# A change to a kernel

A Trainium2 kernel in Tile for eight cores. Each change is traced through the code before it is run; then its result is given, and at the end why.

## The inputs

From the reference program:

~~~python
kernel_name = 'mk_early_fusion_d1_tok_img1024_r4_7d7561'
~~~

The reference program's inputs, by name, type and shape, before any split over the cores:

~~~text
x: bfloat16 [32, 3, 224, 224]
txt: bfloat16 [32, 128, 256]
L0_tok_W_embed: bfloat16 [768, 256]
L0_tok_b_embed: bfloat16 [256]
L0_tok_pos_embed: bfloat16 [1, 196, 256]
L0_attn_Wq: bfloat16 [8, 32, 32]
L0_attn_Wk: bfloat16 [8, 32, 32]
L0_attn_Wv: bfloat16 [8, 32, 32]
L0_attn_W1: bfloat16 [256, 256]
L0_attn_W2: bfloat16 [256, 256]
L0_attn_gn_w: bfloat16 [256]
L0_attn_gn_b: bfloat16 [256]
L0_ffn_gate_w: bfloat16 [8, 256]
L0_ffn_w1: bfloat16 [8, 256, 1024]
L0_ffn_w2: bfloat16 [8, 1024, 256]
~~~

## The kernel

This version passes the check below.

~~~python
import ml_dtypes
import numpy as np
from concourse import bass, mybir
BF = mybir.dt.bfloat16
F32 = mybir.dt.float32
I32 = mybir.dt.int32
ALU = mybir.AluOpType
ACTF = mybir.ActivationFunctionType
AX = mybir.AxisListType
T = 108
NTOK = 324
K_SLOTS = 81
D = 256
E = 8
LN_EPS = 1e-5
GROUPS = [[0, 1], [2, 3]]
START = [0.0, 2.0, 30.0, 32.0]
WIN = 6
LEAD = 1.2
C_ID, C_BD, C_QG, C_KG, C_IOTA, C_MASK, C_SEL = 0, 128, 256, 904, 1552, 1876, 2524
C_END = 2740
I_TOK, I_HI, I_OR, I_LO, I_END = 0, 3, 51, 99, 180
def input_shard_spec():
    eight = ("core_a", "core_b", "hbm")
    return {"x": (eight, None, None, None), "txt": (eight, None, None)}
def _constants():
    heads = 8
    lin = np.linspace(np.log(1.0 / 512.0), np.log(1.0 / 32.0), heads)
    gam = (1.0 - np.exp(lin)).astype(np.float32).astype(np.float64)
    c = np.zeros((128, C_END), np.float64)
    c[:, C_ID : C_ID + 128] = np.eye(128)
    q = np.arange(128)
    c[:, C_BD : C_BD + 128] = (q[:, None] // 32) == (q[None, :] // 32)
    tok = np.arange(NTOK)
    for hf in range(2):
        h = hf * 4 + q // 32
        c[:, C_QG + hf * NTOK : C_QG + (hf + 1) * NTOK] = gam[h][:, None] ** tok[None, :]
        c[:, C_KG + hf * NTOK : C_KG + (hf + 1) * NTOK] = gam[h][:, None] ** -tok[None, :].astype(np.float64)
    c[:, C_IOTA : C_IOTA + NTOK] = tok[None, :] - 162
    slot = np.arange(E * K_SLOTS)
    c[:, C_MASK : C_MASK + E * K_SLOTS] = (q[:, None] % E) == (slot[None, :] // K_SLOTS)
    for i in range(2):
        c[8 * i : 8 * i + 8, C_SEL + i * T : C_SEL + (i + 1) * T] = 1.0
    return c.astype(np.float32).astype(ml_dtypes.bfloat16)
def _int_constants():
    c = np.zeros((T, I_END), np.int32)
    tok = np.arange(T)[:, None] + T * np.arange(3)[None, :]
    c[:, I_TOK : I_TOK + 3] = (tok - 162).astype(np.float32).view(np.int32)
    c[:, I_HI : I_HI + 48] = ~0x1FF
    c[:, I_OR : I_OR + 48] = np.repeat(511 - tok, 16, axis=1)
    c[:, I_LO : I_LO + K_SLOTS] = 0x1FF
    return c
def bcast(ap, dim, n):
    a = ap.unsqueeze(dim)
    shape = list(a.shape)
    shape[dim] = n
    return a.broadcast_to(shape)
def backwards(ap):
    (ps, pn), (s, n) = ap.ap
    return bass.AP(ap.tensor, ap.offset + s * (n - 1), [[ps, pn], [-s, n]])
def kernel(tc, ins, outs):
    nc = tc.nc
    out = outs[0]
    x, txt = ins["x"], ins["txt"]
    const_dram = nc.inline_tensor(_constants(), name="consts")
    iconst_dram = nc.inline_tensor(_int_constants(), name="iconsts")
    ident32_dram = nc.inline_tensor(np.eye(128, dtype=np.float32), name="ident32")
    V, A, P, G = nc.vector, nc.scalar, nc.tensor, nc.gpsimd
    from contextlib import ExitStack
    with ExitStack() as st:
        cp = st.enter_context(tc.sbuf_pool(name="cp", bufs=1))
        wk = st.enter_context(tc.sbuf_pool(name="wk", bufs=2))
        gp = st.enter_context(tc.sbuf_pool(name="gp", bufs=2))
        sm = st.enter_context(tc.sbuf_pool(name="sm", bufs=3))
        pp = st.enter_context(tc.psum_pool(name="pp", bufs=8))
        def bank(dt=F32):
            return pp.tile([128, 512 if dt == F32 else 1024], dt, tag="bank", name="bank")
        con = cp.tile([128, C_END], BF, name="con")
        wemb = cp.tile([96, 8, D], BF, name="wemb")
        xs = [None] * 4
        hs = [None] * 4
        def load_x(b):
            t = wk.tile([96, 3136 + 640], BF, name="xt", tag="xt")
            G.memset(t[:, 3136:], 0.0)
            for gi in range(2):
                for c in range(3):
                    w = 224 - 8 * gi
                    dst = t[48 * gi + 16 * c : 48 * gi + 16 * c + 16, 0:3136].rearrange("p (y w) -> p y w", y=14)
                    src = x[b, c, :, 8 * gi :].rearrange("(y p) w -> p y w", p=16)
                    nc.sync.dma_start(out=dst[:, :, 0:w], in_=src)
            xs[b] = t
        def load_txt(b):
            h = cp.tile([T, 3, D], BF, name=f"h{b}")
            nc.sync.dma_start(out=h[88:108, 1], in_=txt[b, 0:20, :])
            nc.sync.dma_start(out=h[:, 2], in_=txt[b, 20:128, :])
            hs[b] = h
        we = ins["L0_tok_W_embed"].rearrange("(cp g i) e -> g cp i e", g=2, i=8)
        for gi in range(2):
            nc.scalar.dma_start(out=wemb[48 * gi : 48 * gi + 48], in_=we[gi])
        load_x(0)
        pos = cp.tile([T, 2, D], BF, name="pos")
        pe = ins["L0_tok_pos_embed"]
        nc.scalar.dma_start(out=pos[:, 0], in_=pe[0, 0:T, :])
        nc.scalar.dma_start(out=pos[0:88, 1], in_=pe[0, T:196, :])
        nc.scalar.dma_start(out=con[:], in_=const_dram[:, :])
        bemb = cp.tile([T, D], BF, name="bemb")
        G.dma_start(out=bemb[:], in_=ins["L0_tok_b_embed"][:].unsqueeze(0).broadcast_to([T, D]))
        V.tensor_add(pos[:, 0], pos[:, 0], bemb[:])
        V.tensor_add(pos[0:88, 1], pos[0:88, 1], bemb[0:88])
        def load_w(name, src, shape, q):
            t = cp.tile(shape, BF, name=name)
            q.dma_start(out=t[:], in_=src)
            return t
        qkv = []
        for nm in ("Wq", "Wk", "Wv"):
            qkv.append(
                load_w(nm, ins["L0_attn_" + nm].rearrange("(f h) d e -> (h d) f e", f=2), [128, 2, 32], G)
            )
        wq, wkk, wv = qkv
        w1g = load_w("w1g", ins["L0_attn_W1"].rearrange("(f p) e -> p f e", p=128), [128, 2, D], G)
        w2f = load_w("w2f", ins["L0_attn_W2"].rearrange("(f p) e -> p f e", p=128), [128, 2, D], G)
        gate8 = load_w("gate8", ins["L0_ffn_gate_w"][:, :], [E, D], G)
        gn16 = cp.tile([128, 2, 2], BF, name="gn16")
        G.dma_start(out=gn16[:, 0], in_=ins["L0_attn_gn_w"].rearrange("(f p) -> p f", p=128))
        G.dma_start(out=gn16[:, 1], in_=ins["L0_attn_gn_b"].rearrange("(f p) -> p f", p=128))
        ident32 = cp.tile([128, 128], F32, name="ident32")
        G.dma_start(out=ident32[:], in_=ident32_dram[:, :])
        icon = cp.tile([T, I_END], I32, name="icon")
        G.dma_start(out=icon[:], in_=iconst_dram[:, :])
        mhalf = cp.tile([T, 8], F32, name="mhalf")
        G.memset(mhalf[:], -0.5)
        ebase = cp.tile([T, 24], F32, name="ebase")
        G.memset(ebase[:], float(np.float32(np.e)))
        topws = []
        for i in range(2):
            t = cp.tile([48, 162], F32, name=f"topw{i}")
            G.memset(t[:], 0.0)
            topws.append(t)
        gn = cp.tile([128, 2, 2], F32, name="gn")
        G.tensor_scalar(gn[:], gn16[:], 2.0, None, op0=ALU.mult)
        w2g = cp.tile([128, 2, D], BF, name="w2g")
        V.tensor_scalar(w2g[:], w2f[:], 0.5, None, op0=ALU.mult)
        load_txt(0)
        load_x(1)
        load_txt(1)
        w1s = cp.tile([128, E, 2, 1024], BF, name="w1s")
        w2s = cp.tile([128, E, 8, D], BF, name="w2s")
        def load_expert(e):
            nc.sync.dma_start(out=w1s[:, e], in_=ins["L0_ffn_w1"][e].rearrange("(f p) n -> p f n", p=128))
            nc.sync.dma_start(out=w2s[:, e], in_=ins["L0_ffn_w2"][e].rearrange("(f p) n -> p f n", p=128))
        ident = con[:, C_ID : C_ID + 128]
        bd = con[:, C_BD : C_BD + 128]
        iota = con[0:T, C_IOTA : C_IOTA + NTOK]
        qgam = con[:, C_QG : C_QG + 2 * NTOK].rearrange("p (f n) -> p f n", f=2)
        kgam = con[:, C_KG : C_KG + 2 * NTOK].rearrange("p (f n) -> p f n", f=2)
        wT = cp.tile([32, 2, 2, 128], BF, name="wT")
        ps = bank(BF)
        for i, w in enumerate((wq, wkk)):
            for f in range(2):
                P.transpose(ps[0:32, (i * 2 + f) * 128 : (i * 2 + f + 1) * 128], w[:, f, :], ident)
        V.tensor_copy(wT[:].rearrange("p a b c -> p (a b c)"), ps[0:32, 0:512])
        abd = cp.tile([128, 2, 128], BF, name="abd")
        ps = bank()
        for f in range(2):
            P.matmul(ps[:, f * 128 : (f + 1) * 128], lhsT=wT[:, 0, f], rhs=wT[:, 1, f], start=True, stop=True)
        V.tensor_mul(abd[:], ps[:, 0:256].rearrange("p (f n) -> p f n", f=2), bcast(bd, 1, 2))
        vsum = cp.tile([128, 2], F32, name="vsum")
        V.tensor_reduce(vsum[:], wv[:], axis=AX.X, op=ALU.add)
        V.tensor_scalar_mul(vsum[:], vsum[:], 1.0 / 32.0)
        wvc = cp.tile([128, 2, 32], BF, name="wvc")
        V.tensor_sub(wvc[:], wv[:], bcast(vsum[:], 2, 32))
        wvbd = cp.tile([128, 2, 128], BF, name="wvbd")
        for f in range(2):
            V.tensor_mul(
                wvbd[:, f].rearrange("p (h e) -> p h e", h=4),
                bd.rearrange("p (h e) -> p h e", h=4),
                bcast(wvc[:, f], 1, 4),
            )
        gwT = cp.tile([128, 2, E], BF, name="gwT")
        ps = bank(BF)
        for f in range(2):
            P.transpose(ps[:, f * 8 : f * 8 + 8], gate8[:, f * 128 : (f + 1) * 128], ident[0:E, 0:E])
        V.tensor_copy(gwT[:].rearrange("p f e -> p (f e)"), ps[:, 0:16])
        def featmajor(tag):
            t = wk.tile([128, 2, 344], BF, name=tag, tag=tag)
            G.memset(t[:, :, NTOK:], 0.0)
            return t
        def transposed(src):
            t = featmajor("xT")
            ps = bank(BF)
            for f in range(2):
                for c in range(3):
                    P.transpose(
                        ps[:, f * NTOK + c * T : f * NTOK + (c + 1) * T],
                        src[:, c, f * 128 : (f + 1) * 128],
                        ident[0:T, 0:T],
                    )
            A.copy(t[:, :, 0:NTOK], ps[:, 0 : 2 * NTOK].rearrange("p (f n) -> p f n", f=2))
            return t
        def layernorm(src, dst):
            stt = sm.tile([T, 3, 6], F32, name="bnst", tag="bnst")
            mv = sm.tile([T, 3, 2], F32, name="mv", tag="mv")
            rstd = sm.tile([T, 3], F32, name="rstd", tag="rstd")
            for c in (2, 0, 1):
                V.bn_stats(stt[:, c], src[:, c])
            for c in (2, 0, 1):
                V.bn_aggr(mv[:, c], stt[:, c])
            G.tensor_scalar(rstd[:], mv[:, :, 1], LN_EPS, None, op0=ALU.add)
            G.tensor_tensor(rstd[:], rstd[:], mhalf[:, 0:3], op=ALU.pow)
            yield 2.8
            for c in range(3):
                V.tensor_scalar(
                    dst[:, c], src[:, c], mv[:, c, 0:1], rstd[:, c : c + 1], op0=ALU.subtract, op1=ALU.mult
                )
            yield 1.0
        att = {}
        def attention(b):
            xt, h = xs[b], hs[b]
            ps = bank()
            for c in range(2):
                for i in range(8):
                    o = 16 * T * c + i
                    P.matmul(
                        ps[:, c * D : (c + 1) * D],
                        lhsT=xt[:, o : o + 16 * 127 + 1 : 16],
                        rhs=wemb[:, i],
                        start=i == 0,
                        stop=False,
                    )
                n = T if c == 0 else 88
                P.matmul(ps[:, c * D : (c + 1) * D], lhsT=ident[0:n], rhs=pos[0:n, c], start=False, stop=True)
            A.copy(h[:, 0], ps[0:T, 0:D])
            V.tensor_copy(h[0:88, 1], ps[0:88, D : 2 * D])
            yield 3.0
            xn = wk.tile([T, 3, D], BF, name="xn", tag="xn")
            yield from layernorm(h, xn)
            xT = transposed(xn)
            yield 1.5
            xq = wk.tile([128, 2, NTOK], BF, name="xq", tag="xq", bufs=1)
            V.tensor_mul(xq[:], xT[:, :, 0:NTOK], qgam)
            xk = featmajor("xk")
            G.tensor_tensor(xk[:, :, 0:NTOK], xT[:, :, 0:NTOK], kgam, op=ALU.mult)
            qT = featmajor("qT")
            for f in range(2):
                ps = bank()
                P.matmul(ps[:, 0:NTOK], lhsT=abd[:, f], rhs=xq[:, f], start=True, stop=True)
                A.copy(qT[:, f, 0:NTOK], ps[:, 0:NTOK])
            yield 0.8
            v = wk.tile([T, 3, D], BF, name="v", tag="v")
            for cs in ((0, 1), (2,)):
                ps = bank()
                for c in cs:
                    for f in range(2):
                        P.matmul(
                            ps[:, (c % 2) * D + f * 128 : (c % 2) * D + (f + 1) * 128],
                            lhsT=xk[:, f, c * T : c * T + 128],
                            rhs=wvbd[:, f],
                            start=True,
                            stop=True,
                        )
                n = len(cs)
                if n == 2:
                    A.copy(v[:, 0:2].rearrange("p c d -> p (c d)"), ps[0:T, :])
                else:
                    V.tensor_copy(v[:, 2], ps[0:T, 0:D])
            yield 0.6
            pT = wk.tile([T, 24 * T + 20], BF, name="pT", tag="pT")
            G.memset(pT[:, 24 * T :], 0.0)
            def blk(r, c, f):
                return (r * 6 + c * 2 + f) * T
            for cs in ((0, 1), (2,)):
                pss = [bank() for _ in range(4)]
                for ci, c in enumerate(cs):
                    for f in range(2):
                        for r in range(4):
                            P.matmul(
                                pss[r][:, (ci * 2 + f) * T : (ci * 2 + f + 1) * T],
                                lhsT=xT[32 * r : 32 * r + 32, f, c * T : c * T + 128],
                                rhs=qT[32 * r : 32 * r + 32, f, c * T : (c + 1) * T],
                                start=True,
                                stop=True,
                                tile_position=(32 * r, 0),
                            )
                nblk = 2 * len(cs)
                for r in range(4):
                    dst = pT[:, blk(r, cs[0], 0) : blk(r, cs[0], 0) + nblk * T]
                    A.copy(dst, pss[r][0:T, 0 : nblk * T])
                    d3 = dst.rearrange("p (k n) -> p k n", k=nblk)
                    G.affine_select(
                        d3, d3, [[0, nblk], [1, T]], ALU.is_ge, 0.0, base=0, channel_multiplier=-1
                    )
                yield 0.8
            th = wk.tile([128, 2, NTOK], BF, name="th", tag="th", bufs=1)
            sl = wk.tile([128, 2, NTOK], BF, name="sl", tag="sl")
            for f in range(2):
                ps = bank()
                for kf in range(2):
                    P.matmul(
                        ps[:, 0:NTOK],
                        lhsT=w1g[:, kf, f * 128 : (f + 1) * 128],
                        rhs=xT[:, kf, 0:NTOK],
                        start=kf == 0,
                        stop=kf == 1,
                    )
                A.activation(th[:, f], ps[:, 0:NTOK], ACTF.Tanh, scale=0.5)
                V.scalar_tensor_tensor(sl[:, f], th[:, f], 1.0, ps[:, 0:NTOK], op0=ALU.add, op1=ALU.mult)
            sbd = wk.tile([128, 2, 2, 128], BF, name="sbd", tag="sbd")
            pst = bank()
            for f in range(2):
                for s in range(2):
                    for c in range(s + 1):
                        P.matmul(
                            pst[:, (f * 2 + s) * 128 : (f * 2 + s + 1) * 128],
                            lhsT=xn[:, c, f * 128 : (f + 1) * 128],
                            rhs=v[:, c, f * 128 : (f + 1) * 128],
                            start=c == 0,
                            stop=c == s,
                        )
            V.tensor_mul(
                sbd[:].rearrange("p a b n -> p (a b) n"), pst[:].rearrange("p (k n) -> p k n", k=4), bcast(bd, 1, 4)
            )
            yield 2.5
            rc = wk.tile([T, 3 * D], BF, name="rc", tag="rc")
            sq = wk.tile([T, 3 * D], BF, name="sq", tag="sq", bufs=1)
            for cs in ((0, 1), (2,)):
                ret = bank()
                for c in cs:
                    for f in range(2):
                        o = (c % 2) * D + f * 128
                        if c:
                            P.matmul(
                                ret[:, o : o + 128],
                                lhsT=qT[:, f, c * T : c * T + 128],
                                rhs=sbd[:, f, c - 1],
                                start=True,
                                stop=False,
                                skip_group_check=True,
                            )
                        for r in range(4):
                            p0 = blk(r, c, f)
                            P.matmul(
                                ret[:, o + 32 * r : o + 32 * r + 32],
                                lhsT=pT[:, p0 : p0 + 128],
                                rhs=v[:, c, f * 128 + 32 * r : f * 128 + 32 * r + 32],
                                start=c == 0,
                                stop=True,
                                skip_group_check=True,
                            )
                n = len(cs) * D
                A.activation(sq[:, cs[0] * D : cs[0] * D + n], ret[0:T, 0:n], ACTF.Square)
                A.copy(rc[:, cs[0] * D : cs[0] * D + n], ret[0:T, 0:n])
            yield 2.2
            ss = sm.tile([T, 24], F32, name="ss", tag="ss")
            V.tensor_reduce(ss[:], sq[:].rearrange("p (k n) -> p k n", n=32), axis=AX.X, op=ALU.add)
            yield 0.9
            V.tensor_scalar(ss[:], ss[:], 1.0 / 32.0, LN_EPS, op0=ALU.mult, op1=ALU.add)
            yield 0.25
            rs = sm.tile([T, 24], F32, name="rs", tag="rs")
            tmp = sm.tile([T, 24], F32, name="rtmp", tag="rtmp")
            V.tensor_scalar(rs[:].bitcast(I32), ss[:].bitcast(I32), -0.5, 1597463007.0, op0=ALU.mult, op1=ALU.add)
            yield 0.25
            for _ in range(2):
                V.tensor_mul(tmp[:], rs[:], rs[:])
                yield 0.25
                V.scalar_tensor_tensor(tmp[:], tmp[:], -0.5, ss[:], op0=ALU.mult, op1=ALU.mult)
                yield 0.25
                V.scalar_tensor_tensor(rs[:], tmp[:], 1.5, rs[:], op0=ALU.add, op1=ALU.mult)
                yield 0.25
            rn = wk.tile([T, 3, D], BF, name="rn", tag="rn", bufs=1)
            V.tensor_mul(
                rn[:].rearrange("p c (h n) -> p (c h) n", n=32),
                rc[:].rearrange("p (k n) -> p k n", n=32),
                bcast(rs[:], 2, 32),
            )
            yield 1.0
            oT = featmajor("oT")
            prt = bank(BF)
            rT = wk.tile([128, 2, NTOK], BF, name="rT", tag="rT", bufs=1)
            for f in range(2):
                for c in range(3):
                    P.transpose(
                        prt[:, f * NTOK + c * T : f * NTOK + (c + 1) * T],
                        rn[:, c, f * 128 : (f + 1) * 128],
                        ident[0:T, 0:T],
                    )
                A.activation(
                    rT[:, f], prt[:, f * NTOK : (f + 1) * NTOK], ACTF.Identity,
                    bias=gn[:, 1, f : f + 1], scale=gn[:, 0, f : f + 1],
                )
                V.tensor_tensor(oT[:, f, 0:NTOK], sl[:, f], rT[:, f], op=ALU.add)
            yield 2.0
            for cs in ((0, 1), (2,)):
                ph = bank()
                for c in cs:
                    o = (c % 2) * D
                    P.matmul(ph[:, o : o + D], lhsT=ident[0:T], rhs=h[:, c], start=True, stop=False)
                    for f in range(2):
                        P.matmul(
                            ph[:, o : o + D], lhsT=oT[:, f, c * T : c * T + 128], rhs=w2g[:, f],
                            start=False, stop=f == 1,
                        )
                n = len(cs)
                if n == 2:
                    A.copy(h[:, 0:2].rearrange("p c d -> p (c d)"), ph[0:T, :])
                else:
                    V.tensor_copy(h[:, 2], ph[0:T, 0:D])
            yield 2.0
            xn2 = gp.tile([T, 3, D], BF, name="xn2", tag="xn2", bufs=3)
            yield from layernorm(h, xn2)
            xT2 = transposed(xn2)
            yield 1.5
            pz = bank()
            for c in range(3):
                for f in range(2):
                    P.matmul(
                        pz[:, c * E : (c + 1) * E],
                        lhsT=xT2[:, f, c * T : c * T + 128],
                        rhs=gwT[:, f],
                        start=f == 0,
                        stop=f == 1,
                    )
            z = pz[0:T, 0:24].rearrange("p (c e) -> p c e", e=E)
            mx = sm.tile([T, 3], F32, name="mx", tag="mx")
            V.tensor_reduce(mx[:], z, axis=AX.X, op=ALU.max)
            zz = sm.tile([T, 3, E], F32, name="zz", tag="zz", bufs=4)
            V.tensor_sub(zz[:], z, bcast(mx[:], 2, E))
            zf = zz[:].rearrange("p c e -> p (c e)")
            G.tensor_tensor(zf, ebase[:], zf, op=ALU.pow)
            yield 5.5
            V.tensor_reduce(mx[:], zz[:], axis=AX.X, op=ALU.add)
            yield 0.25
            V.reciprocal(mx[:], mx[:])
            yield 0.25
            V.tensor_mul(zz[:], zz[:], bcast(mx[:], 2, E))
            yield 0.25
            V.tensor_scalar(zf, zf, 1e-30, None, op0=ALU.max)
            yield 0.25
            att[b] = (xn2, zz)
        dis = {}
        def route(gi):
            g = GROUPS[gi]
            n = len(g) * E
            key = sm.tile([T, 3, n], F32, name="key", tag="key", bufs=2)
            for i, b in enumerate(g):
                V.tensor_tensor(
                    key[:, :, i * E : (i + 1) * E].bitcast(I32),
                    att[b][1][:].bitcast(I32),
                    icon[:, I_HI : I_HI + 24].rearrange("p (c e) -> p c e", e=E),
                    op=ALU.bitwise_and,
                )
            yield 0.25
            V.tensor_tensor(
                key[:].bitcast(I32),
                key[:].bitcast(I32),
                icon[:, I_OR : I_OR + 48].rearrange("p (c e) -> p c e", c=3)[:, :, 0:n],
                op=ALU.bitwise_or,
            )
            yield 0.3
            ps = bank()
            for c in range(3):
                P.transpose(ps[0:n, c * T : (c + 1) * T], key[:, c], ident32[0:T, 0:T])
            w = topws[gi % 2]
            A.copy(w[0:n], ps[0:n, 0:162])
            V.tensor_copy(w[32 : 32 + n], ps[0:n, 162:NTOK])
            yield 1.5
            m = gp.tile([48, 88], F32, name="m", tag="m")
            for r in range(11):
                m8 = m[:, 8 * r : 8 * r + 8]
                V.max(m8, w[:])
                yield 0.4
                if r < 10:
                    V.match_replace(w[:], m8, w[:], -1.0)
                    yield 0.4
            rb = gp.tile([16, K_SLOTS], F32, name="rb", tag="rb")
            V.tensor_copy(rb[0:n], backwards(m[32 : 32 + n, 0:K_SLOTS]))
            yield 0.3
            V.tensor_tensor(rb[0:n], rb[0:n], m[0:n, 0:K_SLOTS], op=ALU.max)
            yield 0.3
            lo = gp.tile([16, 2, K_SLOTS], I32, name="lo", tag="lo")
            V.tensor_tensor(lo[0:n, 0], rb[0:n].bitcast(I32), icon[0:n, I_LO : I_LO + K_SLOTS], op=ALU.bitwise_and)
            V.tensor_tensor(
                lo[0:n, 1],
                rb[0:n].bitcast(I32),
                bcast(icon[0:n, I_HI : I_HI + 1], 1, K_SLOTS).squeeze(2),
                op=ALU.bitwise_and,
            )
            yield 0.3
            gib = gp.tile([16, 2, K_SLOTS], BF, name="gib", tag="gib")
            V.tensor_scalar(gib[0:n, 0], lo[0:n, 0], -1.0, 349.0, op0=ALU.mult, op1=ALU.add)
            V.tensor_copy(gib[0:n, 1], lo[0:n, 1].bitcast(F32))
            yield 0.3
            zt = gp.tile([16, 2, E * K_SLOTS], BF, name="zt", tag="zt", bufs=1)
            for k in range(2):
                V.tensor_tensor(
                    zt[0:n, k].rearrange("p (e j) -> p e j", e=E),
                    bcast(gib[0:n, k], 1, E),
                    con[0:n, C_MASK : C_MASK + E * K_SLOTS].rearrange("p (e j) -> p e j", e=E),
                    op=ALU.mult,
                )
            yield 0.6
            for i, b in enumerate(g):
                xn2 = att[b][0]
                sel = con[0:n, C_SEL + i * T : C_SEL + (i + 1) * T]
                ib = gp.tile([T, E * K_SLOTS], BF, name="ib", tag="ib", bufs=1)
                for a in range(2):
                    ps = bank()
                    P.matmul(ps[0:T, 0:324], lhsT=sel, rhs=zt[0:n, 0, a * 324 : (a + 1) * 324], start=True, stop=True)
                    A.copy(ib[:, a * 324 : (a + 1) * 324], ps[0:T, 0:324])
                ps = bank()
                for k in range(2):
                    for w6 in range(WIN):
                        o = k * WIN + w6
                        P.matmul(
                            ps[0:T, o : o + 1], lhsT=zt[0:n, k, w6 * T : (w6 + 1) * T], rhs=sel[:, 0:1],
                            start=True, stop=True,
                        )
                col = gp.tile([T, 2 * WIN], F32, name="col", tag="col")
                V.tensor_copy(col[:], ps[0:T, 0 : 2 * WIN])
                yield 1.3
                s = gp.tile([T, 3, E * K_SLOTS], BF, name="onehot", tag="onehot", bufs=1)
                for c in range(3):
                    V.tensor_scalar(
                        s[:, c], ib[:], icon[:, I_TOK + c : I_TOK + c + 1].bitcast(F32), None, op0=ALU.is_equal
                    )
                yield 1.0
                gt = gp.tile([T, WIN * NTOK + 20], BF, name="gt", tag="gt", bufs=3)
                G.memset(gt[:, WIN * NTOK :], 0.0)
                xin = gp.tile([128, 2, E, K_SLOTS], BF, name="xin", tag="xin", bufs=3)
                for a in range(2):
                    for f in range(2):
                        ps = bank()
                        for c in range(3):
                            P.matmul(
                                ps[:, 0:324],
                                lhsT=xn2[:, c, f * 128 : (f + 1) * 128],
                                rhs=s[:, c, a * 324 : (a + 1) * 324],
                                start=c == 0,
                                stop=c == 2,
                            )
                        A.copy(xin[:, f, a * 4 : a * 4 + 4].rearrange("p e j -> p (e j)"), ps[:, 0:324])
                        yield 0.4
                dis[b] = (gt, xin)
                for w6 in range(WIN):
                    V.tensor_scalar(
                        gt[:, w6 * NTOK : (w6 + 1) * NTOK], iota, col[:, w6 : w6 + 1], col[:, WIN + w6 : WIN + w6 + 1],
                        op0=ALU.is_equal, op1=ALU.mult,
                    )
                    yield 0.1
        def ffn(b):
            gt, xin = dis[b]
            h2 = hs[b]
            y = gp.tile([T, WIN, D], BF, name="y", tag="y", bufs=1)
            yT = gp.tile([128, 2, E * K_SLOTS + 20], BF, name="yT", tag="yT")
            G.memset(yT[:, :, E * K_SLOTS :], 0.0)
            def up(e, hT, q):
                ps = bank()
                for k in range(4):
                    fo = q * 4 + k
                    for f in range(2):
                        P.matmul(
                            ps[:, k * K_SLOTS : (k + 1) * K_SLOTS],
                            lhsT=w1s[:, e, f, fo * 128 : (fo + 1) * 128],
                            rhs=xin[:, f, e],
                            start=f == 0,
                            stop=f == 1,
                        )
                A.activation(hT[:, q * 4 * K_SLOTS : (q + 1) * 4 * K_SLOTS], ps[:, 0 : 4 * K_SLOTS], ACTF.Gelu)
            def down(e, hT):
                ps = bank()
                for f in range(2):
                    for fo in range(8):
                        P.matmul(
                            ps[:, f * K_SLOTS : (f + 1) * K_SLOTS],
                            lhsT=w2s[:, e, fo, f * 128 : (f + 1) * 128],
                            rhs=hT[:, fo * K_SLOTS : (fo + 1) * K_SLOTS],
                            start=fo == 0,
                            stop=fo == 7,
                        )
                A.copy(
                    yT[:, :, e * K_SLOTS : (e + 1) * K_SLOTS],
                    ps[:, 0 : 2 * K_SLOTS].rearrange("p (f j) -> p f j", f=2),
                )
            def flip(w6):
                ps = bank(BF)
                for f in range(2):
                    P.transpose(ps[:, f * 128 : (f + 1) * 128], yT[:, f, w6 * T : w6 * T + 128], ident)
                V.tensor_copy(y[:, w6], ps[0:T, 0:D])
            flips = {2: 0, 3: 1, 4: 2, 6: 3, 7: 4, 8: 5}
            prev = None
            for e in range(E + 2):
                hT = None
                if e < E:
                    hT = wk.tile([128, E * K_SLOTS], BF, name="hT", tag="hT", bufs=3)
                    up(e, hT, 0)
                    yield 0.35
                    up(e, hT, 1)
                    yield 0.35
                if prev is not None:
                    down(e - 1, prev)
                    yield 0.66
                if e - 1 in flips:
                    flip(flips[e - 1])
                    yield 0.13
                prev = hT
            outt = gp.tile([T, 3, D], BF, name="outt", tag="outt")
            ov = out[:, :, :].rearrange("(r b) (c p) d -> p r b c d", r=8, c=3)
            for c in range(3):
                po = bank()
                for w6 in range(WIN):
                    o = w6 * NTOK + c * T
                    P.matmul(po[:, 0:D], lhsT=gt[:, o : o + 128], rhs=y[:, w6], start=w6 == 0, stop=w6 == WIN - 1)
                V.tensor_tensor(outt[:, c], po[0:T, 0:D], h2[:, c], op=ALU.add)
                yield 0.8
                recv = gp.tile([T, 8, D], BF, name="recv", tag="recv")
                with tc.collective(replica_groups=[list(range(8))], shared_outs=[recv[:]], sems=1) as cc:
                    (rs,) = cc.sems
                    inc = cc.remote_dma_broadcast_einops(recv[:], outt[:, c], remote_sem=rs, repeat="R p f -> S p R f")
                    cc.wait_inc(rs, inc, acquire=[recv[:]])
                nc.sync.dma_start(out=ov[:, :, b, c], in_=recv[:])
        now = {}
        done = {}
        streams = {}
        for b in range(4):
            streams[("A", b)] = attention(b)
            now[("A", b)] = START[b]
        routed = set()
        def launch(key, t):
            kind, k = key
            if kind == "A":
                for gi, g in enumerate(GROUPS):
                    if k in g and all(("A", b) in done for b in g):
                        streams[("R", gi)] = route(gi)
                        now[("R", gi)] = max(done[("A", b)] for b in g)
            else:
                if kind == "R":
                    routed.update(GROUPS[k])
                for b in range(4):
                    if b in routed and ("F", b) not in now and (b == 0 or ("F", b - 1) in done):
                        streams[("F", b)] = ffn(b)
                        now[("F", b)] = max(t, done.get(("F", b - 1), 0.0))
                        break
        Eng = mybir.EngineType
        loads = {4.0: [("x", 2)], 10.0: [("x", 3)], 12.0: [("e", e) for e in range(E)]}
        with tc.tile_pool(name='none', bufs=1) if False else ExitStack():
            while streams:
                key = min(streams, key=lambda k: (now[k], k))
                for t in sorted(loads):
                    if t <= now[key]:
                        for kind, k in loads.pop(t):
                            if kind == "e":
                                load_expert(k)
                            else:
                                load_x(k)
                                load_txt(k)
                try:
                    d = next(streams[key])
                    busy = any(k[0] != "F" for k in streams)
                    now[key] += d * (LEAD if key[0] == "F" and busy else 1.0)
                except StopIteration:
                    done[key] = now[key]
                    del streams[key]
                    launch(key, now[key])
~~~

## The check

Each version is built for the chip and then run in the instruction-level simulator with its race detector on. The run must end, and the outputs must be finite and agree with the reference within bounds. A version can fail by a data race, a semaphore race, a deadlock, NaN or inf, wrong values, a read of memory that it has not written, or a refusal by the build. The simulator fills memory that was never written with NaN and refuses most reads of bytes that still belong to an earlier tile. Tile gives a tile its slot at its first write; tiles of one tag take their slots in the order in which the code first writes them, while other ready work may be reordered; a deadlock over slots is found when the kernel is built. The race detector takes semaphore waits and drains, with what follows from them, as order. Queue order serves between TensorE's matmuls and transposes, except in the row-tile case below; on another engine it does not order a compute instruction's write after an earlier compute instruction's read, whatever the distance. It also counts as data races, when nothing orders them, two engines on one PSUM bank and 32-partition quadrant, reads included; two matmuls from different row tiles of one tiling mode into one bank and quadrant; and two Pool instructions in which different Q7 cores both read or both write the same 16 partitions, the cores being counted from each operand's start partition. A wait on an engine's compute instruction covers its earlier compute instructions. Most reads of SBUF or PSUM bytes last written under another tensor's name are refused, padding included.

## Change 1, to the kernel above

~~~diff
--- before.py
+++ after.py
@@ -14,9 +14,10 @@
 E = 8
 LN_EPS = 1e-5
 GROUPS = [[0, 1], [2, 3]]
-START = [0.0, 2.0, 30.0, 32.0]
+START = [0.0, 2.0, 6.0, 10.0]
 WIN = 6
 LEAD = 1.2
+SLOTS = 11
 C_ID, C_BD, C_QG, C_KG, C_IOTA, C_MASK, C_SEL = 0, 128, 256, 904, 1552, 1876, 2524
 C_END = 2740
 I_TOK, I_HI, I_OR, I_LO, I_END = 0, 3, 51, 99, 180
@@ -71,6 +72,8 @@
         cp = st.enter_context(tc.sbuf_pool(name="cp", bufs=1))
         wk = st.enter_context(tc.sbuf_pool(name="wk", bufs=2))
         gp = st.enter_context(tc.sbuf_pool(name="gp", bufs=2))
+        xp = st.enter_context(tc.sbuf_pool(name="xp", bufs=4))
+        sp = st.enter_context(tc.sbuf_pool(name="sp", bufs=SLOTS))
         sm = st.enter_context(tc.sbuf_pool(name="sm", bufs=3))
         pp = st.enter_context(tc.psum_pool(name="pp", bufs=8))
         def bank(dt=F32):
@@ -79,9 +82,10 @@
         wemb = cp.tile([96, 8, D], BF, name="wemb")
         xs = [None] * 4
         hs = [None] * 4
+        def slot():
+            return sp.tile([128, 4096], BF, name="slot", tag="slot")
         def load_x(b):
-            t = wk.tile([96, 3136 + 640], BF, name="xt", tag="xt")
-            G.memset(t[:, 3136:], 0.0)
+            t = xp.tile([128, 3264], BF, name="xt", tag="xt")[0:96]
             for gi in range(2):
                 for c in range(3):
                     w = 224 - 8 * gi
@@ -143,11 +147,24 @@
         load_txt(0)
         load_x(1)
         load_txt(1)
-        w1s = cp.tile([128, E, 2, 1024], BF, name="w1s")
-        w2s = cp.tile([128, E, 8, D], BF, name="w2s")
+        for b in (2, 3):
+            load_x(b)
+            load_txt(b)
+        w1s = [None] * E
+        w2s = [None] * E
         def load_expert(e):
-            nc.sync.dma_start(out=w1s[:, e], in_=ins["L0_ffn_w1"][e].rearrange("(f p) n -> p f n", p=128))
-            nc.sync.dma_start(out=w2s[:, e], in_=ins["L0_ffn_w2"][e].rearrange("(f p) n -> p f n", p=128))
+            t = slot()
+            w1s[e] = t[:, 0:2048].rearrange("p (f n) -> p f n", f=2)
+            w2s[e] = t[:, 2048:4096].rearrange("p (f n) -> p f n", f=8)
+            for w, src in ((w1s[e], ins["L0_ffn_w1"][e]), (w2s[e], ins["L0_ffn_w2"][e])):
+                ld = nc.sync.dma_start(out=w, in_=src.rearrange("(f p) n -> p f n", p=128))
+                if e >= SLOTS - 8:
+                    tc.add_manual_dep(
+                        ld.ins,
+                        marks[3].ins.name,
+                        mybir.DependencyInfo(mybir.DependencyClass.NoSync, mybir.DependencyReason.DATA),
+                        reason="the batches take their slots first",
+                    )
         ident = con[:, C_ID : C_ID + 128]
         bd = con[:, C_BD : C_BD + 128]
         iota = con[0:T, C_IOTA : C_IOTA + NTOK]
@@ -181,12 +198,10 @@
         for f in range(2):
             P.transpose(ps[:, f * 8 : f * 8 + 8], gate8[:, f * 128 : (f + 1) * 128], ident[0:E, 0:E])
         V.tensor_copy(gwT[:].rearrange("p f e -> p (f e)"), ps[:, 0:16])
-        def featmajor(tag):
-            t = wk.tile([128, 2, 344], BF, name=tag, tag=tag)
-            G.memset(t[:, :, NTOK:], 0.0)
-            return t
-        def transposed(src):
-            t = featmajor("xT")
+        def wide(full):
+            return T if full else 128
+        def transposed(src, t):
+            t = t.rearrange("p (f n) -> p f n", f=2)
             ps = bank(BF)
             for f in range(2):
                 for c in range(3):
@@ -195,7 +210,7 @@
                         src[:, c, f * 128 : (f + 1) * 128],
                         ident[0:T, 0:T],
                     )
-            A.copy(t[:, :, 0:NTOK], ps[:, 0 : 2 * NTOK].rearrange("p (f n) -> p f n", f=2))
+            A.copy(t, ps[:, 0 : 2 * NTOK].rearrange("p (f n) -> p f n", f=2))
             return t
         def layernorm(src, dst):
             stt = sm.tile([T, 3, 6], F32, name="bnst", tag="bnst")
@@ -214,46 +229,54 @@
                 )
             yield 1.0
         att = {}
+        marks = {}
         def attention(b):
             xt, h = xs[b], hs[b]
             ps = bank()
             for c in range(2):
                 for i in range(8):
                     o = 16 * T * c + i
+                    n = 128 if c == 0 else 88
                     P.matmul(
-                        ps[:, c * D : (c + 1) * D],
-                        lhsT=xt[:, o : o + 16 * 127 + 1 : 16],
+                        ps[0:n, c * D : (c + 1) * D],
+                        lhsT=xt[:, o : o + 16 * (n - 1) + 1 : 16],
                         rhs=wemb[:, i],
                         start=i == 0,
                         stop=False,
                     )
-                n = T if c == 0 else 88
-                P.matmul(ps[:, c * D : (c + 1) * D], lhsT=ident[0:n], rhs=pos[0:n, c], start=False, stop=True)
+                k = T if c == 0 else 88
+                P.matmul(ps[0:n, c * D : (c + 1) * D], lhsT=ident[0:k, 0:n], rhs=pos[0:k, c], start=False, stop=True)
             A.copy(h[:, 0], ps[0:T, 0:D])
             V.tensor_copy(h[0:88, 1], ps[0:88, D : 2 * D])
             yield 3.0
-            xn = wk.tile([T, 3, D], BF, name="xn", tag="xn")
+            s1, s2 = slot(), slot()
+            pT = s1[0:T, 0 : 24 * T]
+            xk = s1[:, 2592:3240].rearrange("p (f n) -> p f n", f=2)
+            qT = s1[:, 3240:3888].rearrange("p (f n) -> p f n", f=2)
+            xn = s2[0:T, 0:768].rearrange("p (c d) -> p c d", c=3)
+            v = s2[0:T, 768:1536].rearrange("p (c d) -> p c d", c=3)
+            rc = s2[0:T, 1536:2304]
+            sl = s2[:, 2304:2952].rearrange("p (f n) -> p f n", f=2)
             yield from layernorm(h, xn)
-            xT = transposed(xn)
+            xT = transposed(xn, s2[:, 2952:3600])
+            xTf = s2[:, 2952:3600]
             yield 1.5
-            xq = wk.tile([128, 2, NTOK], BF, name="xq", tag="xq", bufs=1)
+            xq = wk.tile([128, 2, NTOK], BF, name="xq", tag="xq")
             V.tensor_mul(xq[:], xT[:, :, 0:NTOK], qgam)
-            xk = featmajor("xk")
-            G.tensor_tensor(xk[:, :, 0:NTOK], xT[:, :, 0:NTOK], kgam, op=ALU.mult)
-            qT = featmajor("qT")
+            marks[b] = G.tensor_tensor(xk[:, :, 0:NTOK], xT[:, :, 0:NTOK], kgam, op=ALU.mult)
             for f in range(2):
                 ps = bank()
                 P.matmul(ps[:, 0:NTOK], lhsT=abd[:, f], rhs=xq[:, f], start=True, stop=True)
                 A.copy(qT[:, f, 0:NTOK], ps[:, 0:NTOK])
             yield 0.8
-            v = wk.tile([T, 3, D], BF, name="v", tag="v")
             for cs in ((0, 1), (2,)):
                 ps = bank()
                 for c in cs:
                     for f in range(2):
+                        n = wide(f and c == 2)
                         P.matmul(
-                            ps[:, (c % 2) * D + f * 128 : (c % 2) * D + (f + 1) * 128],
-                            lhsT=xk[:, f, c * T : c * T + 128],
+                            ps[0:n, (c % 2) * D + f * 128 : (c % 2) * D + (f + 1) * 128],
+                            lhsT=xk.rearrange("p f n -> p (f n)")[:, f * NTOK + c * T : f * NTOK + c * T + n],
                             rhs=wvbd[:, f],
                             start=True,
                             stop=True,
@@ -264,8 +287,6 @@
                 else:
                     V.tensor_copy(v[:, 2], ps[0:T, 0:D])
             yield 0.6
-            pT = wk.tile([T, 24 * T + 20], BF, name="pT", tag="pT")
-            G.memset(pT[:, 24 * T :], 0.0)
             def blk(r, c, f):
                 return (r * 6 + c * 2 + f) * T
             for cs in ((0, 1), (2,)):
@@ -273,9 +294,10 @@
                 for ci, c in enumerate(cs):
                     for f in range(2):
                         for r in range(4):
+                            o, n = f * NTOK + c * T, wide(f and c == 2)
                             P.matmul(
-                                pss[r][:, (ci * 2 + f) * T : (ci * 2 + f + 1) * T],
-                                lhsT=xT[32 * r : 32 * r + 32, f, c * T : c * T + 128],
+                                pss[r][0:n, (ci * 2 + f) * T : (ci * 2 + f + 1) * T],
+                                lhsT=xTf[32 * r : 32 * r + 32, o : o + n],
                                 rhs=qT[32 * r : 32 * r + 32, f, c * T : (c + 1) * T],
                                 start=True,
                                 stop=True,
@@ -290,8 +312,7 @@
                         d3, d3, [[0, nblk], [1, T]], ALU.is_ge, 0.0, base=0, channel_multiplier=-1
                     )
                 yield 0.8
-            th = wk.tile([128, 2, NTOK], BF, name="th", tag="th", bufs=1)
-            sl = wk.tile([128, 2, NTOK], BF, name="sl", tag="sl")
+            th = wk.tile([128, 2, NTOK], BF, name="th", tag="th")
             for f in range(2):
                 ps = bank()
                 for kf in range(2):
@@ -320,17 +341,17 @@
                 sbd[:].rearrange("p a b n -> p (a b) n"), pst[:].rearrange("p (k n) -> p k n", k=4), bcast(bd, 1, 4)
             )
             yield 2.5
-            rc = wk.tile([T, 3 * D], BF, name="rc", tag="rc")
-            sq = wk.tile([T, 3 * D], BF, name="sq", tag="sq", bufs=1)
+            sq = wk.tile([T, 3 * D], BF, name="sq", tag="sq")
             for cs in ((0, 1), (2,)):
                 ret = bank()
                 for c in cs:
                     for f in range(2):
                         o = (c % 2) * D + f * 128
                         if c:
+                            n, q0 = wide(f and c == 2), 3240 + f * NTOK + c * T
                             P.matmul(
-                                ret[:, o : o + 128],
-                                lhsT=qT[:, f, c * T : c * T + 128],
+                                ret[0:n, o : o + 128],
+                                lhsT=s1[:, q0 : q0 + n],
                                 rhs=sbd[:, f, c - 1],
                                 start=True,
                                 stop=False,
@@ -338,9 +359,10 @@
                             )
                         for r in range(4):
                             p0 = blk(r, c, f)
+                            n = wide(f and c == 2)
                             P.matmul(
-                                ret[:, o + 32 * r : o + 32 * r + 32],
-                                lhsT=pT[:, p0 : p0 + 128],
+                                ret[0:n, o + 32 * r : o + 32 * r + 32],
+                                lhsT=pT[:, p0 : p0 + n],
                                 rhs=v[:, c, f * 128 + 32 * r : f * 128 + 32 * r + 32],
                                 start=c == 0,
                                 stop=True,
@@ -366,16 +388,16 @@
                 yield 0.25
                 V.scalar_tensor_tensor(rs[:], tmp[:], 1.5, rs[:], op0=ALU.add, op1=ALU.mult)
                 yield 0.25
-            rn = wk.tile([T, 3, D], BF, name="rn", tag="rn", bufs=1)
+            rn = wk.tile([T, 3, D], BF, name="rn", tag="rn")
             V.tensor_mul(
                 rn[:].rearrange("p c (h n) -> p (c h) n", n=32),
-                rc[:].rearrange("p (k n) -> p k n", n=32),
+                rc.rearrange("p (k n) -> p k n", n=32),
                 bcast(rs[:], 2, 32),
             )
             yield 1.0
-            oT = featmajor("oT")
+            oT = wk.tile([128, 2 * NTOK], BF, name="oT", tag="oT")
             prt = bank(BF)
-            rT = wk.tile([128, 2, NTOK], BF, name="rT", tag="rT", bufs=1)
+            rT = wk.tile([128, 2, NTOK], BF, name="rT", tag="rT")
             for f in range(2):
                 for c in range(3):
                     P.transpose(
@@ -387,16 +409,18 @@
                     rT[:, f], prt[:, f * NTOK : (f + 1) * NTOK], ACTF.Identity,
                     bias=gn[:, 1, f : f + 1], scale=gn[:, 0, f : f + 1],
                 )
-                V.tensor_tensor(oT[:, f, 0:NTOK], sl[:, f], rT[:, f], op=ALU.add)
+                V.tensor_tensor(oT[:, f * NTOK : (f + 1) * NTOK], sl[:, f], rT[:, f], op=ALU.add)
             yield 2.0
             for cs in ((0, 1), (2,)):
                 ph = bank()
                 for c in cs:
                     o = (c % 2) * D
-                    P.matmul(ph[:, o : o + D], lhsT=ident[0:T], rhs=h[:, c], start=True, stop=False)
+                    n = wide(c == 2)
+                    P.matmul(ph[0:n, o : o + D], lhsT=ident[0:T, 0:n], rhs=h[:, c], start=True, stop=False)
                     for f in range(2):
+                        q0 = f * NTOK + c * T
                         P.matmul(
-                            ph[:, o : o + D], lhsT=oT[:, f, c * T : c * T + 128], rhs=w2g[:, f],
+                            ph[0:n, o : o + D], lhsT=oT[:, q0 : q0 + n], rhs=w2g[:, f],
                             start=False, stop=f == 1,
                         )
                 n = len(cs)
@@ -405,16 +429,16 @@
                 else:
                     V.tensor_copy(h[:, 2], ph[0:T, 0:D])
             yield 2.0
-            xn2 = gp.tile([T, 3, D], BF, name="xn2", tag="xn2", bufs=3)
+            xn2 = gp.tile([T, 3, D], BF, name="xn2", tag="xn2", bufs=4)
             yield from layernorm(h, xn2)
-            xT2 = transposed(xn2)
+            xT2 = transposed(xn2, wk.tile([128, 2 * NTOK], BF, name="xT2", tag="xT2")[:])
             yield 1.5
             pz = bank()
             for c in range(3):
                 for f in range(2):
                     P.matmul(
-                        pz[:, c * E : (c + 1) * E],
-                        lhsT=xT2[:, f, c * T : c * T + 128],
+                        pz[0:T, c * E : (c + 1) * E],
+                        lhsT=xT2[:, f, c * T : (c + 1) * T],
                         rhs=gwT[:, f],
                         start=f == 0,
                         stop=f == 1,
@@ -523,9 +547,9 @@
                         s[:, c], ib[:], icon[:, I_TOK + c : I_TOK + c + 1].bitcast(F32), None, op0=ALU.is_equal
                     )
                 yield 1.0
-                gt = gp.tile([T, WIN * NTOK + 20], BF, name="gt", tag="gt", bufs=3)
-                G.memset(gt[:, WIN * NTOK :], 0.0)
-                xin = gp.tile([128, 2, E, K_SLOTS], BF, name="xin", tag="xin", bufs=3)
+                hold = xp.tile([128, 3264], BF, name="xt", tag="xt")
+                gt = hold[0:T, 0 : WIN * NTOK]
+                xin = hold[:, 1964:3260].rearrange("p (f e j) -> p f e j", f=2, e=E)
                 for a in range(2):
                     for f in range(2):
                         ps = bank()
@@ -550,8 +574,7 @@
             gt, xin = dis[b]
             h2 = hs[b]
             y = gp.tile([T, WIN, D], BF, name="y", tag="y", bufs=1)
-            yT = gp.tile([128, 2, E * K_SLOTS + 20], BF, name="yT", tag="yT")
-            G.memset(yT[:, :, E * K_SLOTS :], 0.0)
+            yT = gp.tile([128, 2, E * K_SLOTS], BF, name="yT", tag="yT")
             def up(e, hT, q):
                 ps = bank()
                 for k in range(4):
@@ -559,7 +582,7 @@
                     for f in range(2):
                         P.matmul(
                             ps[:, k * K_SLOTS : (k + 1) * K_SLOTS],
-                            lhsT=w1s[:, e, f, fo * 128 : (fo + 1) * 128],
+                            lhsT=w1s[e][:, f, fo * 128 : (fo + 1) * 128],
                             rhs=xin[:, f, e],
                             start=f == 0,
                             stop=f == 1,
@@ -571,7 +594,7 @@
                     for fo in range(8):
                         P.matmul(
                             ps[:, f * K_SLOTS : (f + 1) * K_SLOTS],
-                            lhsT=w2s[:, e, fo, f * 128 : (f + 1) * 128],
+                            lhsT=w2s[e][:, fo, f * 128 : (f + 1) * 128],
                             rhs=hT[:, fo * K_SLOTS : (fo + 1) * K_SLOTS],
                             start=fo == 0,
                             stop=fo == 7,
@@ -583,7 +606,7 @@
             def flip(w6):
                 ps = bank(BF)
                 for f in range(2):
-                    P.transpose(ps[:, f * 128 : (f + 1) * 128], yT[:, f, w6 * T : w6 * T + 128], ident)
+                    P.transpose(ps[0:T, f * 128 : (f + 1) * 128], yT[:, f, w6 * T : (w6 + 1) * T], ident)
                 V.tensor_copy(y[:, w6], ps[0:T, 0:D])
             flips = {2: 0, 3: 1, 4: 2, 6: 3, 7: 4, 8: 5}
             prev = None
@@ -608,7 +631,8 @@
                 po = bank()
                 for w6 in range(WIN):
                     o = w6 * NTOK + c * T
-                    P.matmul(po[:, 0:D], lhsT=gt[:, o : o + 128], rhs=y[:, w6], start=w6 == 0, stop=w6 == WIN - 1)
+                    n = wide(c == 2)
+                    P.matmul(po[0:n, 0:D], lhsT=gt[:, o : o + n], rhs=y[:, w6], start=w6 == 0, stop=w6 == WIN - 1)
                 V.tensor_tensor(outt[:, c], po[0:T, 0:D], h2[:, c], op=ALU.add)
                 yield 0.8
                 recv = gp.tile([T, 8, D], BF, name="recv", tag="recv")
@@ -640,18 +664,12 @@
                         now[("F", b)] = max(t, done.get(("F", b - 1), 0.0))
                         break
         Eng = mybir.EngineType
-        loads = {4.0: [("x", 2)], 10.0: [("x", 3)], 12.0: [("e", e) for e in range(E)]}
-        with tc.tile_pool(name='none', bufs=1) if False else ExitStack():
+        loads = list(range(E))
+        with ExitStack():
             while streams:
                 key = min(streams, key=lambda k: (now[k], k))
-                for t in sorted(loads):
-                    if t <= now[key]:
-                        for kind, k in loads.pop(t):
-                            if kind == "e":
-                                load_expert(k)
-                            else:
-                                load_x(k)
-                                load_txt(k)
+                while loads and (loads[0] < SLOTS - 8 or 3 in marks):
+                    load_expert(loads.pop(0))
                 try:
                     d = next(streams[key])
                     busy = any(k[0] != "F" for k in streams)
~~~

### Trace

1. The hunks in order.
- `START` becomes 0, 2, 6, 10, and `SLOTS = 11` is new.
- New pools: `xp` (4 bufs) and `sp` (11 bufs).
- `slot()` is [128, 4096] bf16. `load_x` uses `xp`, keeps partitions 0:96 and drops its tail memset.
- All four images load up front. Each expert's weights become one `slot` tile, with a manual dependency from expert 3 on.
- `featmajor` goes. `transposed` writes into a given AP.
- The embedding takes n = 128 or 88.
- Per batch, `s1` holds `pT`, `xk`, `qT`, and `s2` holds `xn`, `v`, `rc`, `sl`, `xT`.
- Matmul widths become `wide(...)`, 128 or 108. Several `wk` tags go from 1 to 2 bufs, and `xn2` gets 4.
- `gt` and `xin` share a `hold` tile under tag `xt`.
- `yT` loses its padding and `flip` takes 108 columns.
- The main loop loads experts by `loads[0] < SLOTS - 8 or 3 in marks`.

2. Embedding. The tail past column 3136 is no longer zeroed; is it read? For c=0 the last column is 7 + 16·127 = 2039. For c=1, o is at most 1735, and 1735 + 16·87 = 3127 < 3136. On partitions 48..95 only 216 of every 224 columns are written. A token reads 16·px + i, at most 208 + 7 = 215, so nothing unwritten is read. The position matmul uses `ident[0:k, 0:n]`: k=108, n=128, then k=88, n=88; the shapes agree. The second `start` clears bits in a bank where the c=0 group is already complete. The c=1 rows read are 0:88, exactly those written.

3. Slot layout. In `s1`, `pT` is 0:2592, `xk` 2592:3240, `qT` 3240:3888. In `s2` the five parts end at 768, 1536, 2304, 2952, 3600. Nothing overlaps and all is within 4096.

4. Do the 128-wide weight reads leave written bytes?
- `xk`, f=0, c=2: 216..344 runs into the f=1 half, written by the same `G.tensor_tensor`. f=1, c=1 ends at 560. f=1, c=2 is cut to 108 and ends at 648.
- `xTf` has the same offsets, over the full `A.copy(t, ...)`.
- `qT` in `s1`: f=0, c=2 is 3456..3584; f=1, c=2 ends at 3888. Both halves are copied before the retention step.
- `pT`: r=0, c=0 reads 20 columns of the next block. r=3, c=2, f=0 is 2376..2504. r=3, c=2, f=1 is 2484..2592 with n=108. All 24 blocks are written by both `cs` passes before retention.
- `oT`: f=1, c=1 ends at 560. c=2 uses 108, ending at 648.
- `gt`: w6=5, c=1 is 1728..1856; c=2 ends at 1944 = 6·324.
- `yT`: w6=5 ends at 648.
Every read byte belongs to this tile and is written. Junk rows 108..127 stay in PSUM unread, since evacuations take `0:T`.

5. PSUM. In retention with c=2, f=1 the `qT` matmul starts 108 rows and the four `pT` matmuls add to the same 108 rows. The Trainium skill's PSUM page says bits clear per bank and quadrant and are set by column; 108 rows touch four quadrants, like 128. Each later 32-column add lands on columns that the first matmul set. A second `start` in the bank (f=1) clears bits of the finished f=0 group only. Scores keep one bank for each row tile r.

6. Flip: input [128, 108], output `ps[0:T, 128 columns]`, identity 128×128. This is legal and of the input dtype. It needs columns up to 108·(w6+1). Flip 0 comes after experts 0..2 (243 columns), flip 3 after expert 6 (567 ≥ 432), flip 5 after expert 8−1 = 7 (648).

7. `sp` order. Before any stream runs, `loads[0] < 3` writes experts 0, 1, 2. Each batch then first writes `s2` (`xn`) at +5.8 and `s1` (`xk`) at +8.3: eight more, 11 in all, none waiting. `marks[3]` is set at 10 + 8.3, after the last of these. Experts 3..7 come after it in the code and take five slots released by the batches. `s1` ends with retention and `s2` with `sl` in the `oT` sum, neither of which needs an expert. On the sync queue all image and text loads precede these loads, and only output stores follow. Could the manual edge be backwards? The call has the form `add_manual_dep(from_inst, to_inst.name, ...)`. With the load as dependent it repeats the slot order. The reverse reading would make `marks[3]` wait on a load which itself waits for its slot. The given `reason` and the already traced target fit the first reading, but the direction is not spelled out, so some risk remains.

8. `wk` and `sm` with four interleaved streams: does a first write wait for a use later in the code? `sbd` lives +11.3 to +13.8, written at 11.3, 13.3, 17.3, 21.3: at most two live. `sq` lives 2.2 and `oT` 2.0 with the same spacing. `ss`/`rs` live under 3, three bufs. `mx` is written at 29.2, 31.2, 35.2, 39.2, and the first ends about 35.2, with three bufs. `mv` lives 2.8; its two uses are 20 apart. `zz` and `xn2` have four bufs. Every wait points backwards.

9. The routes now overlap: route 0 starts at 37.7, route 1 at 45.7. The one-buf tags: `zt` of route 0 is written at 49.35 and last read at 54.45; route 1 writes at 57.35. `ib` of batch 1 is last read at 55.75; route 1 writes at 57.95. `onehot` of batch 1 is last read about 57.95; route 1 writes at 59.25. `col`: at 57.95 only batch 1's is live, two bufs. `topws` has one tile per group. No cycle.

10. Tag `xt`: four images, then four `hold` tiles, four slots. Each `hold` waits only for embedding matmuls far earlier in the code. `xin` is 1964:3260, 1296 = 2·8·81 elements, inside 3264, and does not meet `gt`.

11. Space per partition, in bytes: `cp` 26120; `wk` 21152 + 3888 = 25040; `gp` 36832; `xp` 4·6528 = 26112; `sp` 11·8192 = 90112; `sm` 1992. The sum is 206208, and padding to 32 B adds under 1 KiB. The SBUF page leaves about 208 KiB = 212992 usable, so it fits.

12. Engines: Pool operands (`xk`, `affine_select`) are SBUF and start at partition 0, so each Q7 core keeps its own partitions. The two-input Vector operations with slot operands (`xT`, `rc`, `sl`) also start at partition 0. `marks` is filled before `load_expert(3)` reads it, and `w1s[e]` is set well before any `ffn` stream.

13. No fault survives. The riskiest new access is the 128-wide weight read into the neighbouring half or block, closed by `wide(f and c == 2)` cutting the last one to 108. The riskiest construct is the expert loads sharing slots, closed by `loads[0] < SLOTS - 8 or 3 in marks`, which puts all eight batch slots first. The forecast is a pass, with a slot deadlock through the manual edge as the main remaining doubt.

Verdict before the run: it passes the check (chance of passing: 77 in 100).

### Result

The version passed the check.

## Why change 1 passed

A near version deadlocked:

~~~text
concourse.bass_interp.DeadlockException: Deadlock detected!
Tile slot_622 (needed by I-623, InstDMACopy from kernel.py::159) is waiting for a slot of tag 'slot' (without tag= or offset=, a tile's tag is its name) of pool 'sp' (bufs=11); all of that tag's slots are held by slot_266, slot_278, slot_279, slot_344, slot_601, slot_604, slot_607, slot_610, slot_613, slot_616, slot_619.
If the tiles on a line above must be live at the same time, raise bufs= for their tag or give some of them another tag.
Core 0, ins I-627, InstTensorTensor from kernel.py::258 deadlocked waiting for instruction I-623, InstDMACopy from kernel.py::159 to start in instruction I-627
[cut]
~~~

From that version to this one (the hunks that bear on the fault; 3 others are left out):

~~~diff
--- before.py
+++ after.py
@@ -157,6 +157,13 @@
             w1s[e] = t[:, 0:2048].rearrange("p (f n) -> p f n", f=2)
             w2s[e] = t[:, 2048:4096].rearrange("p (f n) -> p f n", f=8)
-            nc.sync.dma_start(out=w1s[e], in_=ins["L0_ffn_w1"][e].rearrange("(f p) n -> p f n", p=128))
-            nc.sync.dma_start(out=w2s[e], in_=ins["L0_ffn_w2"][e].rearrange("(f p) n -> p f n", p=128))
+            for w, src in ((w1s[e], ins["L0_ffn_w1"][e]), (w2s[e], ins["L0_ffn_w2"][e])):
+                ld = nc.sync.dma_start(out=w, in_=src.rearrange("(f p) n -> p f n", p=128))
+                if e >= SLOTS - 8:
+                    tc.add_manual_dep(
+                        ld.ins,
+                        marks[3].ins.name,
+                        mybir.DependencyInfo(mybir.DependencyClass.NoSync, mybir.DependencyReason.DATA),
+                        reason="the batches take their slots first",
+                    )
         ident = con[:, C_ID : C_ID + 128]
         bd = con[:, C_BD : C_BD + 128]
@@ -223,4 +230,5 @@
             yield 1.0
         att = {}
+        marks = {}
         def attention(b):
             xt, h = xs[b], hs[b]
@@ -256,5 +264,5 @@
             xq = wk.tile([128, 2, NTOK], BF, name="xq", tag="xq")
             V.tensor_mul(xq[:], xT[:, :, 0:NTOK], qgam)
-            G.tensor_tensor(xk[:, :, 0:NTOK], xT[:, :, 0:NTOK], kgam, op=ALU.mult)
+            marks[b] = G.tensor_tensor(xk[:, :, 0:NTOK], xT[:, :, 0:NTOK], kgam, op=ALU.mult)
             for f in range(2):
                 ps = bank()
@@ -656,16 +665,10 @@
                         break
         Eng = mybir.EngineType
-        loads = {14.0: [("e", e) for e in range(E)]}
+        loads = list(range(E))
         with ExitStack():
             while streams:
                 key = min(streams, key=lambda k: (now[k], k))
-                for t in sorted(loads):
-                    if t <= now[key]:
-                        for kind, k in loads.pop(t):
-                            if kind == "e":
-                                load_expert(k)
-                            else:
-                                load_x(k)
-                                load_txt(k)
+                while loads and (loads[0] < SLOTS - 8 or 3 in marks):
+                    load_expert(loads.pop(0))
                 try:
                     d = next(streams[key])
~~~

The easiest break was slot order in pool `sp`. The rule, given with the check, is that tiles of one tag are first written in code order.

The near version issued all eight experts at 14.0. By then the batches had first-written five slots, and batch 0's `s1` had ended at 13.8. The message fits: four older slots and seven experts held all 11, and I-623, an expert load, needed a twelfth. I-627, a `TensorTensor` that is likely batch 2's first `s1` write (`xk`, 14.3), waited for I-623 to start.

The held batch slots are freed only by later code. Likely that code was blocked through tag `bank`: batch 2's value matmuls (15.1) need `xk`, while batch 1's retention (15.8) and batch 0's `prt` bank (19.9) come after them. The message is cut, so that link is not shown.

Here `while loads and (loads[0] < SLOTS - 8 or 3 in marks):` issues experts 0 to 2 first. The eight batch slots then make 11 without waiting. Experts 3 to 7 follow `marks[3]`, batch 3's first `s1` write, and take slots that need no expert to be released. The manual dependency, read with the load as the dependent, states that order again. Neither guard was run alone.

On a chip. No chip run of this version is shown, and a pass in the simulator leaves that open.

The trace in hindsight. Step 7 decided it: three experts plus eight batch slots make 11, and later experts wait only for batch work. Step 13's "puts all eight batch slots first" is false: experts 0, 1 and 2 come first, and the eight precede only experts 3 to 7. Step 8's "its two uses are 20 apart" is false: the layernorms start at +3.0 and +23.9, so 20.9; the conclusion stands. Step 7 rested partly on a guess about the direction of `add_manual_dep`; the pass settles that it closes no cycle here. The byte total, 206208, recounts correctly, and the pass settles that it fits.

To carry over. When long-lived weights and interleaved batches share one slot tag, list the first writes in code order and check that every write beyond `bufs` waits only for releases that do not depend on a later first write of that tag.
